# A change to a kernel

A Trainium2 kernel in Tile for eight cores. Each change is traced through the code before it is run; then its result is given, and at the end why.

## The reference

~~~python
import numpy as np
import jax
import jax.numpy as jnp
def _softmax(x, axis=-1):
    return jax.nn.softmax(x, axis=axis)
def _gelu(x):
    return jax.nn.gelu(x, approximate=True)
def _silu(x):
    return jax.nn.silu(x)
def _sigmoid(x):
    return jax.nn.sigmoid(x)
def _layernorm(x, axis=-1, eps=1e-5):
    m = jnp.mean(x, axis=axis, keepdims=True)
    v = jnp.var(x, axis=axis, keepdims=True)
    return (x - m) / jnp.sqrt(v + eps)
def _scatter_add(tgt, idx, src, axis=0):
    return tgt.at[idx].add(src)
def _segment_sum(src, seg, n):
    return jax.ops.segment_sum(src, seg, n)
kernel_name = 'mk_rec_standalone_d1_rec_c916c6'
def setup_float32(seed: int = 0):
    np.random.seed(seed)
    _w = jnp.asarray
    def _rec_inputs():
        import jax
        import jax.numpy as jnp
        _rk = jax.random.key(0)
        r_embedded_features = -0.000611745 + 1.00059 * jax.random.normal(jax.random.fold_in(_rk, 1), (1024, 39, 16), jnp.float32)
        return r_embedded_features
    r_embedded_features = _rec_inputs()
    def _L0_rec_setup():
        import jax, jax.numpy as jnp
        import numpy as np
        B, F0, D = (4096, 39, 16)
        CIN = [128, 128, 128]
        def _cin_layer(X0, Xi, W, b):
            H = W.shape[0]
            F0_, Fi = (X0.shape[1], Xi.shape[1])
            Wr = W.reshape(H, F0_, Fi)
            return jnp.einsum('hjk,bjd,bkd->bhd', Wr, X0, Xi) + b[None, :, None]
        key = jax.random.key(0)
        ks = jax.random.split(key, 4)
        x = jax.random.normal(ks[0], (B, F0, D), dtype=jnp.float32)
        fields = [F0] + CIN
        inp = {'embedded_features': x}
        for i in range(len(CIN)):
            cin = F0 * fields[i]
            cout = fields[i + 1]
            kw = jax.random.fold_in(ks[1], i)
            inp[f'W{i}'] = jax.random.normal(kw, (cout, cin), dtype=jnp.float32) / np.sqrt(cin)
            inp[f'b{i}'] = jnp.zeros((cout,), dtype=jnp.float32)
        return inp
    _L0_rec_all = _L0_rec_setup()
    _L0_rec_in = {k: v for k, v in _L0_rec_all.items() if k in ('W0', 'b0', 'W1', 'b1', 'W2', 'b2', )}
    del _L0_rec_all
    return {
        "r_embedded_features": r_embedded_features,
        "L0_rec_W0": _L0_rec_in["W0"],
        "L0_rec_b0": _L0_rec_in["b0"],
        "L0_rec_W1": _L0_rec_in["W1"],
        "L0_rec_b1": _L0_rec_in["b1"],
        "L0_rec_W2": _L0_rec_in["W2"],
        "L0_rec_b2": _L0_rec_in["b2"],
    }
def reference_float32(r_embedded_features, L0_rec_W0, L0_rec_b0, L0_rec_W1, L0_rec_b1, L0_rec_W2, L0_rec_b2):
    import jax
    import jax.numpy as jnp
    def _L0_rec_ref(embedded_features, W0, b0, W1, b1, W2, b2):
        import jax, jax.numpy as jnp
        import numpy as np
        B, F0, D = (4096, 39, 16)
        CIN = [128, 128, 128]
        def _cin_layer(X0, Xi, W, b):
            H = W.shape[0]
            F0_, Fi = (X0.shape[1], Xi.shape[1])
            Wr = W.reshape(H, F0_, Fi)
            return jnp.einsum('hjk,bjd,bkd->bhd', Wr, X0, Xi) + b[None, :, None]
        X0 = embedded_features
        Ws = [(W0, b0), (W1, b1), (W2, b2)]
        Xi = X0
        res = []
        for W, b in Ws:
            Xi = _cin_layer(X0, Xi, W, b)
            res.append(Xi.sum(axis=2))
        return jnp.concatenate(res, axis=1)
    y = _L0_rec_ref(r_embedded_features, L0_rec_W0, L0_rec_b0, L0_rec_W1, L0_rec_b1, L0_rec_W2, L0_rec_b2)
    return y
_drawn_inputs = setup_float32
def setup_float32(seed=0):
    import zlib
    import numpy as np
    out = dict(_drawn_inputs(seed))
    spreads = {'L0_rec_b0': (0.0, 0.1), 'L0_rec_b1': (0.0, 0.1), 'L0_rec_b2': (0.0, 0.1)}
    factors = {}
    for name, (base, spread) in spreads.items():
        noise = np.random.default_rng([zlib.crc32(name.encode()), seed]).standard_normal(out[name].shape)
        drawn = base * np.exp(spread * noise) if base else spread * noise
        out[name] = jnp.asarray(drawn.astype(out[name].dtype))
    for name, factor in factors.items():
        out[name] = (out[name] * factor).astype(out[name].dtype)
    return out
def setup_inputs():
    return {k: jnp.asarray(v).astype(jnp.bfloat16) for k, v in setup_float32(0).items()}
def reference(**inputs):
    out = reference_float32(**{k: v.astype(jnp.float32) for k, v in inputs.items()})
    return jax.tree.map(lambda v: v.astype(jnp.bfloat16), out)
~~~

## The kernel

This version passes the check below.

~~~python
from contextlib import ExitStack
import concourse.bass as bass
from concourse import mybir
from concourse.masks import make_identity
BF = mybir.dt.bfloat16
F32 = mybir.dt.float32
ACTF = mybir.ActivationFunctionType
MULT = mybir.AluOpType.mult
ADD = mybir.AluOpType.add
ET = mybir.EngineType
AXX = mybir.AxisListType.X
F = 39
D = 16
H = 128
P = 128
NB = [16, 32, 32, 32, 16]
NC = len(NB)
B0 = [sum(NB[:c]) for c in range(NC)]
BL = B0[-1]
XR = 59
def input_shard_spec():
    return {"r_embedded_features": (("core_a", "core_b", "hbm"), None, None),
            "L0_rec_W2": (("core_a", "core_b", "hbm"), None)}
def view(ap, dims, off=0, parts=None, p0=0):
    p = ap.ap[0]
    return bass.AP(ap.tensor, ap.offset + p0 * p[0] + off, [[p[0], parts or p[1]]] + [list(x) for x in dims])
def kernel(tc, ins, outs):
    nc = tc.nc
    x0 = ins["r_embedded_features"]
    w0, w1, w2 = (ins["L0_rec_W%d" % i] for i in range(3))
    b0, b1, b2 = (ins["L0_rec_b%d" % i] for i in range(3))
    out = outs[0]
    with (
        tc.tile_pool(name="const", bufs=1) as cst,
        tc.tile_pool(name="zp", bufs=4) as zp,
        tc.tile_pool(name="bp", bufs=2) as bp,
        tc.tile_pool(name="ps", bufs=2, space=bass.MemoryType.PSUM) as ps,
        tc.tile_pool(name="ps1", bufs=1, space=bass.MemoryType.PSUM) as ps1,
        tc.tile_pool(name="dr", bufs=1, space=bass.MemoryType.DRAM) as dr,
        ExitStack() as ms,
    ):
        ms.enter_context(tc.manual_schedule(engines={ET.PE, ET.DVE, ET.Activation, ET.SP, ET.Pool}))
        def ctile(shape, dt, name):
            return cst.tile(shape, dt, name=name)
        wb = ctile([P, 58, F], BF, "wb")
        w1n = bp.tile([P, F * H], BF, name="w1n", tag="wn", bufs=1)
        bb = ctile([P, 3], BF, "bb")
        w0v = w0[:, :].rearrange("h (j k) -> h j k", j=F)
        def load_w1(a, b):
            nc.sync.dma_start(out=w1n[:, a * H:b * H], in_=w1[:, a * H:b * H])
        xt0 = ctile([P, 256], BF, "xt0")
        xs = dr.tile([XR, 2048], BF, name="xs")
        x0v = x0[:, :, :].rearrange("b j d -> j b d")
        def load_x(dst, r0, r1, ba, bb_):
            nc.sync.dma_start(out=dst[r0:r1, ba * D:bb_ * D].rearrange("p (b d) -> p b d", d=D),
                              in_=x0v[r0 % F:r0 % F + r1 - r0, ba:bb_, :])
        nc.vector.memset(xt0[64:P, :], 0.0)
        load_x(xt0, 0, F, 0, NB[0])
        load_x(xt0, F, 64, 0, NB[0])
        nc.sync.dma_start(out=wb[:, 0:F, :], in_=w0v)
        nc.sync.dma_start(out=wb[:, F:58, :], in_=w0v[:, 0:58 - F, :])
        load_w1(36, 39)
        load_w1(0, 4)
        e1_ = B0[2]
        load_x(xs, 0, F, 0, e1_)
        load_x(xs, F, XR, NB[0], e1_)
        ident = ctile([P, P], BF, "ident")
        make_identity(nc, ident[:])
        load_w1(4, 12)
        for i, b in enumerate((b0, b1, b2)):
            nc.sync.dma_start(out=bb[:, i:i + 1], in_=b[:].unsqueeze(1))
        b1x = ctile([P, H], BF, "b1x")
        b2w = ctile([P, H], BF, "b2w")
        def load_bx(t, bias):
            v = bias[:]
            nc.sync.dma_start(out=t[:], in_=bass.AP(v.tensor, v.offset, [[0, P], [1, H]]))
        load_bx(b1x, b1)
        load_w1(12, 20)
        wz = ctile([P, 512], BF, "wz")
        nc.vector.memset(wz[:], 0.0)
        def warm(k, n=512):
            wp = ps1.tile([P, 512], F32, name="wp", tag="acc1")
            for _ in range(k):
                nc.tensor.matmul(wp[:, 0:n], lhsT=wz[:, 0:P], rhs=wz[:, 0:n], start=True, stop=True)
        warm(5)
        idd = ctile([P, 59], BF, "idd")
        nc.vector.tensor_copy(out=idd[:, 0:F], in_=ident[:, 0:F])
        nc.vector.tensor_copy(out=idd[:, F:59], in_=ident[:, 0:59 - F])
        sel = ctile([P, 8, 3, F], BF, "sel")
        nc.vector.tensor_copy(out=sel[:, 7, :, :], in_=view(ident[:], [[0, 3], [1, F]]))
        nc.vector.tensor_copy(out=sel[:, 0:7, :, :], in_=view(idd[:], [[3, 7], [1, 3], [1, F]]))
        rsel = ctile([P, 4, 4, 32], BF, "rsel")
        mask = ctile([P, 8], F32, "mask")
        mask2 = ctile([P, 2], F32, "mask2")
        xq = ctile([P, 16, 48], BF, "xq")
        e1 = ctile([P, P], BF, "e1")
        e16 = ctile([P, P], BF, "e16")
        bf = ctile([P, 3], F32, "bf")
        b2x = ctile([P, 1], F32, "b2x")
        for r in range(4):
            nc.scalar.copy(out=rsel[:, r, :, :], in_=view(ident[:], [[0, 4], [4, 32]], r))
        for t, val in ((e1, 1.0), (e16, float(D))):
            nc.gpsimd.memset(t[:], 0.0)
            nc.gpsimd.memset(t[0:1, :], val)
        def small_consts():
            nc.vector.tensor_reduce(out=mask[:], in_=ident[:].rearrange("p (b d) -> p b d", d=D), axis=AXX, op=ADD)
            nc.vector.tensor_reduce(out=mask2[:], in_=mask[:].rearrange("p (q e) -> p e q", e=2), axis=AXX, op=ADD)
            with nc.allow_low_precision("sum of one 1 and three 0"):
                nc.vector.tensor_reduce(out=qsum[:], in_=ident[:].rearrange("p (g b) -> p b g", b=32), axis=AXX, op=ADD)
            nc.vector.tensor_scalar_mul(out=b2x[:], in0=bf[:, 2:3], scalar1=16.0)
        wa = ctile([P, F, 58], BF, "wa")
        nc.gpsimd.tensor_copy(out=wa[:, :, F:58], in_=wb[:, 0:F, 0:58 - F])
        nc.gpsimd.tensor_copy(out=wa[:, 33:F, 0:F], in_=wb[:, 33:F, :])
        ws = ctile([P, 7, 3, F], BF, "ws")
        w0t = ctile([117, 7, H], BF, "w0t")
        def w0_add(eng, a, b):
            ns = 3 if b < 7 else 2
            eng.tensor_tensor(out=ws[:, a:b, 0:ns, :], in0=view(wa[:], [[3, b - a], [1, ns], [59, F]], 3 * a),
                                    in1=view(wb[:], [[3 * F, b - a], [F, ns], [F + 1, F]], 3 * F * a), op=ADD)
        def w0_tr():
            for a, b in ((0, 4), (4, 7)):
                tpw = ps1.tile([117, b - a, H], BF, name="tpw", tag="res") if a == 0 else \
                    ps.tile([117, b - a, H], BF, name="tpw", tag="t")
                for t in range(a, b):
                    m = 117 if t < 6 else 78
                    nc.tensor.transpose(tpw[0:m, t - a, :], view(ws[:], [[1, m]], t * 117), ident[:])
                if a == 0:
                    nc.scalar.copy(out=w0t[:, 0:4, :], in_=tpw[:])
                else:
                    nc.scalar.copy(out=w0t[:, 4:6, :], in_=tpw[:, 0:2, :])
                    nc.scalar.copy(out=w0t[0:78, 6, :], in_=tpw[0:78, 2, :])
        ar = ctile([117, 2048], BF, "ar")
        xsv = xs[:, :]
        XW = xsv.ap[0][0]
        def xsrc(dims, off):
            return bass.AP(xsv.tensor, xsv.offset + off, [list(x) for x in dims])
        def load_bt(c, bt=None, sa=0, sb=3):
            n, o = NB[c] * D, B0[c] * D
            if bt is None:
                bt = bp.tile([117, 7, n], BF, name="bt", tag="bt")
                nc.sync.dma_start(out=ar[:, o:o + n], in_=xsrc([[0, 3], [XW, F], [1, n]], o))
            for s in range(sa, sb):
                nt = 7 if s < 2 else 6
                nc.sync.dma_start(out=bt[s * F:(s + 1) * F, 0:nt, :], in_=xsrc([[XW, F], [3 * XW, nt], [1, n]], o + s * XW))
            return bt
        def load_xr_nat(c, xr=None):
            n, o = NB[c] * D, B0[c] * D
            xr = xr or bp.tile([P, 12, n], BF, name="xr", tag="xr")
            nc.sync.dma_start(out=xr[:, 9:12, :], in_=xsrc([[0, 128], [XW, 3], [1, n]], o + 36 * XW))
            return xr
        def load_xg(c, xr, g, eng=None):
            n, o = NB[c] * D, B0[c] * D
            (eng or nc.sync).dma_start(out=xr[:, g, :], in_=xsrc([[XW, 4], [0, 32], [1, n]], o + 4 * g * XW))
        def load_xr(c, xr, ga, gb, eng=None, js=range(4)):
            n, o = NB[c] * D, B0[c] * D
            for j in js:
                (eng or nc.sync).dma_start(out=xr[32 * j:32 * j + 32, ga:gb, :],
                                           in_=xsrc([[0, 32], [4 * XW, gb - ga], [1, n]], o + (4 * ga + j) * XW))
        w1t = ctile([P, F, H], BF, "w1t")
        w2t = ctile([P, F, H], BF, "w2t")
        w2m = ctile([P, 624], BF, "w2m")
        def w2_load():
            nc.sync.dma_start_transpose(out=w2m[:].rearrange("p (j k) -> p j k", k=16), in_=w2[:, :])
        def w2_share():
            return gather(w2m[:], 624, "w2g")
        def w2_place(w2g, b):
            a, e = 8 * b, min(8 * b + 8, F)
            nc.scalar.copy(out=view(w2t[:], [[H, e - a], [16, 8], [1, 16]], a * H),
                           in_=view(w2g[:], [[16, e - a], [624, 8], [1, 16]], a * 16))
        def prep_w(dst, i0, srcs, eng=0, defer=None):
            for q in range(0, len(srcs), 8):
                n = min(8, len(srcs) - q)
                tpw = ps.tile([P, 8, H], BF, name="tpw2", tag="t")
                for i in range(n):
                    nc.tensor.transpose(tpw[:, i, :], srcs[q + i], ident[:])
                if defer is not None:
                    defer.append(lambda tpw=tpw, q=q, n=n: (nc.vector.tensor_copy if eng else nc.scalar.copy)(
                        out=dst[:, i0 + q:i0 + q + n, :], in_=tpw[:, 0:n, :]))
                elif eng:
                    nc.vector.tensor_copy(out=dst[:, i0 + q:i0 + q + n, :], in_=tpw[:, 0:n, :])
                else:
                    nc.scalar.copy(out=dst[:, i0 + q:i0 + q + n, :], in_=tpw[:, 0:n, :])
        def w1g(g):
            return [view(w1n[:], [[4, 128]], 4 * g * H + r) for r in range(4)]
        x1 = ctile([P, 2048], BF, "x1")
        def l1_mm(acc, z, m, a, b, last=6):
            for t in range(a, b):
                nc.tensor.matmul(acc[:], lhsT=w0t[0:m, t, :], rhs=z[0:m, t - a, :], start=(t == 0), stop=(t == last))
        def rep_x1(c):
            n, o = NB[c] * D, B0[c] * D
            xk = bp.tile([P, 4, n], BF, name="xk", tag="xk")
            for r in range(4):
                rp = ps.tile([P, n], F32, name="rp", tag="g" if r < 2 else "t")
                nc.tensor.matmul(rp[:], lhsT=view(rsel[:], [[1, 128]], r * 128), rhs=x1[:, o:o + n], start=True, stop=True)
                nc.scalar.copy(out=xk[:, r, :], in_=rp[:])
            return xk
        def x1_evac(c, acc):
            n, o = NB[c] * D, B0[c] * D
            nc.scalar.activation(out=x1[:, o:o + n], in_=acc[:], func=ACTF.Identity, bias=bf[:, 0:1])
        nps = []
        def l1_first():
            n = NB[0] * D
            ap_ = ps.tile([117, n], F32, name="selp", tag="g")
            nc.tensor.matmul(ap_[:], lhsT=view(sel[:], [[1, 117]], 7 * 117), rhs=xt0[:], start=True, stop=True)
            nc.scalar.copy(out=ar[:, 0:n], in_=ap_[:])
            nc.scalar.copy(out=wa[:, 0:33, 0:F], in_=wb[:, 0:33, :])
            for g in range(3):
                load_xg(0, xr[0], g)
            load_w1(20, 28)
            zs = []
            bqs = []
            for q in range(4):
                a, b = 2 * q, min(2 * q + 2, 7)
                m = 117 if b < 7 else 78
                bq = ps.tile([117, 2, n], F32, name="selp", tag=("acc2", "g")[q % 2])
                for t in range(a, b):
                    nc.tensor.matmul(bq[0:m, t - a, :], lhsT=view(sel[:], [[1, m]], t * 117), rhs=xt0[:],
                                     start=True, stop=True)
                bqs.append((bq, m, a, b))
            for q in (0, 1, 3, 2):
                bq, m, a, b = bqs[q]
                if q == 2:
                    nc.vector.memset(view(wb[:], [[F + 1, F]]), 0.0)
                    w0_add(nc.vector, 0, 4)
                    w0_add(nc.vector, 4, 6)
                    w0_add(nc.vector, 6, 7)
                    load_xr(0, xr[0], 3, 9, nc.gpsimd)
                z = ctile([117, 2, n], BF, "z0%d" % q)
                nc.vector.tensor_tensor(out=z[0:m, 0:b - a, :], in0=bq[0:m, 0:b - a, :],
                                        in1=view(ar[:], [[0, b - a], [1, n]], 0, parts=m), op=MULT)
                zs.append((z, m, a, b))
            warm(3)
            prep_w(w1t, 36, [view(w1n[:], [[1, 128]], j * H) for j in (36, 37, 38)])
            late = []
            prep_w(w1t, 0, w1g(0), 1, late)
            w0_tr()
            nc.vector.tensor_copy(out=bf[:], in_=bb[:])
            late.pop()()
            np0 = ps.tile([P, 2, n], F32, name="np0", tag="acc2")
            for i in range(2):
                nc.tensor.matmul(np0[:, i, :], lhsT=view(ident[:], [[0, 128]], 36 + i),
                                 rhs=xt0[:], start=True, stop=True)
            acc = ps1.tile([P, n], F32, name="acc1", tag="acc1")
            for z, m, a, b in zs:
                l1_mm(acc, z, m, a, b, 5)
            x1_evac(0, acc)
            np1 = ps.tile([P, n], F32, name="np1", tag="t")
            nc.tensor.matmul(np1[:], lhsT=view(ident[:], [[0, 128]], 38), rhs=xt0[:], start=True, stop=True)
            tp12 = ps.tile([P, 8, H], BF, name="tpw2", tag="t")
            for i, w in enumerate(w1g(1) + w1g(2)):
                nc.tensor.transpose(tp12[:, i, :], w, ident[:])
            zn = zp.tile([P, 3, n], BF, name="zs", tag="zs", bufs=4)
            nc.vector.tensor_tensor(out=zn[:, 0:2, :], in0=np0[:], in1=view(x1[:], [[0, 2], [1, n]], 0), op=MULT)
            nc.vector.tensor_tensor(out=zn[:, 2, :], in0=np1[:], in1=x1[:, 0:n], op=MULT)
            xk = bp.tile([P, 4, n], BF, name="xk", tag="xk")
            for h in range(2):
                rp = ps.tile([P, 2, n], F32, name="rp", tag="g")
                for r in range(2):
                    nc.tensor.matmul(rp[:, r, :], lhsT=view(rsel[:], [[1, 128]], (2 * h + r) * 128), rhs=x1[:, 0:n],
                                     start=True, stop=True)
                nc.scalar.copy(out=xk[:, 2 * h:2 * h + 2, :], in_=rp[:])
            nc.vector.tensor_copy(out=w1t[:, 4:8, :], in_=tp12[:, 0:4, :])
            nc.scalar.copy(out=w1t[:, 8:12, :], in_=tp12[:, 4:8, :])
            nps.append(zn)
            return xk
        def l1_z(c, bt, a, b, eng, tag):
            n, o = NB[c] * D, B0[c] * D
            m = 117 if b < 7 else 78
            z = zp.tile([P, b - a, n], BF, name="zl", **tag)
            eng.tensor_tensor(out=z[0:m, :, :], in0=bt[0:m, a:b, :],
                              in1=view(ar[:], [[0, b - a], [1, n]], o, parts=m), op=MULT)
            return z
        def layer1(c, bt, mid=None, z7=None):
            n, o = NB[c] * D, B0[c] * D
            acc = ps1.tile([P, n], F32, name="acc1", tag="acc1")
            for a, b in ((0, 2), (2, 4), (4, 6), (6, 7)) if c == 1 else ((0, 3), (3, 6), (6, 7)):
                m = 117 if b < 7 else 78
                z = z7 if b == 7 and z7 else l1_z(c, bt, a, b, nc.vector, dict(tag="z"))
                l1_mm(acc, z, m, a, b)
            x1_evac(c, acc)
            if c == 1:
                return None
            xd = dr.tile([P, n], BF, name="xd%d" % c)
            nc.sync.dma_start(out=xd[:, :], in_=x1[:, o:o + n])
            if mid:
                mid()
            xk = bp.tile([P, 4, n], BF, name="xk", tag="xk")
            xdv = xd[:, :]
            def rd(r0, r1):
                nc.sync.dma_start(out=xk[:, r0:r1, :], in_=bass.AP(
                    xdv.tensor, xdv.offset + r0 * n, [[0, 4], [4 * n, 32], [1, (r1 - r0) * n]]))
            if c == 2:
                rd(0, 1)
                load_xr(2, xr[2], 5, 9)
                rd(1, 4)
            elif c == 3:
                rd(0, 1)
                rd(1, 4)
            else:
                rd(0, 4)
            return xk
        x2t = ctile([P, 16, P], BF, "x2t")
        G = ctile([P, 40, P], BF, "G")
        G4 = ctile([P, 40, 32], BF, "G4")
        qsum = ctile([P, 32], BF, "qsum")
        def l2_acc(c):
            n, ng = NB[c] * D, NB[c] // 8
            if c == NC - 1:
                accs = [ps.tile([P, H], F32, name="acc2", tag="acc2")[:], ps1.tile([P, H], F32, name="acc2b", tag="acc1")[:]]
                nc.tensor.matmul(accs[1], lhsT=e1[:], rhs=b1x[:], start=True, stop=False)
                return accs
            acc = ps.tile([P, n], F32, name="acc2", tag="acc2")
            return [acc[:, i * H:(i + 1) * H] for i in range(ng)] + [acc[:]]
        def l2_mm(c, acc, k, z, stop, groups=None):
            ng = NB[c] // 8
            for i in groups or range(ng):
                nc.tensor.matmul(acc[i], lhsT=z[:, i * H:(i + 1) * H], rhs=w1t[:, k, :],
                                 start=(i == 0 and k == (0 if c == 1 else 36)),
                                 stop=stop and (i == ng - 1 or c == NC - 1))
        def nat_z(c, xr, eng):
            n, o = NB[c] * D, B0[c] * D
            if eng is nc.vector:
                z = zp.tile([P, 3, n], BF, name="zs", tag="zs", bufs=4)
                eng.tensor_tensor(out=z[:], in0=xr[:, 9:12, :], in1=view(x1[:], [[0, 3], [1, n]], o), op=MULT)
            else:
                z = zp.tile([P, 3, n], BF, name="nz", tag="nz", bufs=1)
                for i in range(3):
                    eng.tensor_tensor(out=z[:, i, :], in0=xr[:, 9 + i, :], in1=x1[:, o:o + n], op=MULT)
            return z
        def l2_nat(c, acc, z):
            for i in range(3):
                l2_mm(c, acc, 36 + i, z[:, i, :], False)
        def l2_uz(c, xr, xk, r, ga, gb):
            n = NB[c] * D
            z = zp.tile([P, gb - ga, n], BF, name="z", tag="z")
            nc.vector.tensor_tensor(out=z[:], in0=xr[:, ga:gb, :], in1=view(xk[:], [[0, gb - ga], [1, n]], r * n), op=MULT)
            return z
        def l2_pz(c, xr, xk, r, g):
            n = NB[c] * D
            z = zp.tile([P, n], BF, name="pz", tag="pz", bufs=2)
            nc.gpsimd.tensor_tensor(out=z[:], in0=xr[:, g, :], in1=xk[:, r, :], op=MULT)
            return z
        def l2_unit(c, acc, xr, xk, r, ga, gb, last=False, z=None, pz=None):
            if z is None:
                z = l2_uz(c, xr, xk, r, ga, gb - 1 if pz else gb)
            if pz:
                for g in range(ga, gb):
                    l2_mm(c, acc, 4 * g + r, pz if g == gb - 1 else z[:, g - ga, :], last and g == gb - 1)
                return
            if last and c == NC - 1:
                for i in range(NB[c] // 8):
                    for g in range(ga, gb):
                        l2_mm(c, acc, 4 * g + r, z[:, g - ga, :], g == gb - 1, [i])
            else:
                for g in range(ga, gb):
                    l2_mm(c, acc, 4 * g + r, z[:, g - ga, :], last and g == gb - 1)
        def l2_gz(c, xr, xk, g, pool=False):
            n = NB[c] * D
            if pool:
                z = zp.tile([P, 4, n], BF, name="pg", tag="pg", bufs=1)
                for r in range(4):
                    nc.gpsimd.tensor_tensor(out=z[:, r, :], in0=xk[:, r, :], in1=xr[:, g, :], op=MULT)
                return z
            z = zp.tile([P, 4, n], BF, name="zs", tag="zs", bufs=4)
            nc.vector.tensor_tensor(out=z[:], in0=xk[:], in1=view(xr[:], [[0, 4], [1, n]], g * n), op=MULT)
            return z
        def l2_g(c, acc, xr, xk, g, last=False, z=None):
            if z is None:
                z = l2_gz(c, xr, xk, g)
            for r in range(4):
                l2_mm(c, acc, 4 * g + r, z[:, r, :], last and r == 3)
        def l2_end(c, acc):
            t0 = B0[c] // 8
            nt = NB[c] // 8
            if c == NC - 1:
                nc.vector.tensor_tensor(out=x2t[:, t0, :], in0=acc[0], in1=b1x[:], op=ADD)
                nc.scalar.copy(out=x2t[:, t0 + 1, :], in_=acc[1])
            elif c in (0, NC - 2):
                nc.vector.tensor_tensor(out=x2t[:, t0:t0 + nt, :], in0=acc[-1], in1=view(b1x[:], [[0, nt], [1, H]]), op=ADD)
            else:
                raw = zp.tile([P, nt, H], F32, name="raw", tag="raw", bufs=1)
                nc.scalar.copy(out=raw[:], in_=acc[-1].rearrange("p (t k) -> p t k", k=H))
                nc.gpsimd.tensor_tensor(out=x2t[:, t0:t0 + nt, :], in0=raw[:], in1=view(b1x[:], [[0, nt], [1, H]]), op=ADD)
        bd = ctile([P, 16, 2, 40], BF, "bd")
        def prep_bd(a, b_):
            for b in range(a, b_):
                nc.scalar.activation(out=bd[:, :, b, :], in_=xq[:, :, 0:40], func=ACTF.Copy, scale=mask2[:, b:b + 1])
        def gram_g(c):
            nt, t0 = NB[c] // 8, B0[c] // 8
            gps = [ps.tile([P, nt, 2, 40], F32, name="gp", tag=("g", "t")[i % 2]) for i in range(4)]
            for t in range(nt):
                for i in range(4):
                    nc.tensor.matmul(gps[i][:, t, :, :], lhsT=x2t[32 * i:32 * i + 32, t0 + t, :],
                                     rhs=bd[32 * i:32 * i + 32, t0 + t, :, :], start=True, stop=True)
            for i in range(4):
                dst = view(G[:], [[8, nt], [1, 2], [P, 40]], B0[c] + 2 * i)
                if c == NC - 1:
                    dst = view(G4[:], [[8, nt], [1, 2], [32, 40]], 2 * i)
                if c == NC - 1 and i % 2 == 1 or c == NC - 2 and i == 3:
                    pend.append((dst, gps[i]))
                else:
                    nc.scalar.copy(out=dst, in_=gps[i][:])
        def gram_last(c):
            t0 = B0[c] // 8
            for t in range(NB[c] // 8):
                if t == 0:
                    gps = [ps.tile([P, 2, 40], F32, name="gp", tag=("g", "t")[i % 2]) for i in range(4)]
                else:
                    gps = [(ps if i < 2 else ps1).tile([P, 2, 40], F32, name="gp", tag=("acc2", "acc2", "res", "acc1")[i])
                           for i in range(4)]
                for i in range(4):
                    nc.tensor.matmul(gps[i][:], lhsT=x2t[32 * i:32 * i + 32, t0 + t, :],
                                     rhs=bd[32 * i:32 * i + 32, t0 + t, :, :], start=True, stop=True)
                for i in range(4):
                    (nc.scalar.copy if i % 2 == 0 else nc.vector.tensor_copy)(
                        out=view(G4[:], [[1, 2], [32, 40]], 8 * t + 2 * i), in_=gps[i][:])
        pend = []
        def flush():
            for dst, gp in pend:
                nc.vector.tensor_copy(out=dst, in_=gp[:])
            pend.clear()
        r0s = ctile([P, P], BF, "r0s")
        r0t = ctile([P, 48, D - 2], F32, "r0t")
        def r0_sum(a, b):
            v = x1[:, a * D:b * D].rearrange("p (b d) -> p b d", d=D)
            w = D // 2
            while w:
                t = r0s[:, a:b].unsqueeze(2) if w == 1 else r0t[:, 0:b - a, D - 2 * w:D - w]
                nc.gpsimd.tensor_tensor(out=t, in0=v[:, :, 0:w], in1=v[:, :, w:2 * w], op=ADD)
                v, w = t, w // 2
        def gather(src, w, name):
            every = ctile([src.shape[0], 8, w], BF, name)
            with tc.collective(replica_groups=[list(range(8))], shared_outs=[every[:]], sems=1) as cc:
                (recv,) = cc.sems
                inc = cc.remote_dma_broadcast_einops(every[:], src, remote_sem=recv, repeat="R p f -> S p R f")
                cc.wait_inc(recv, inc, acquire=[every[:]])
            return every
        outv = out[:, :].rearrange("(r b) h -> b r h", r=8)
        xr = {0: bp.tile([P, 12, NB[0] * D], BF, name="xr", tag="xr")}
        xk = {0: l1_first()}
        bt = load_bt(1)
        load_w1(28, 36)
        xr[1] = bp.tile([P, 12, NB[1] * D], BF, name="xr", tag="xr")
        load_x(xs, 0, F, e1_, B0[3])
        load_x(xs, F, XR, e1_, B0[3])
        load_xr(1, xr[1], 0, 6)
        load_xr_nat(1, xr[1])
        load_xr(1, xr[1], 6, 9)
        acc = l2_acc(0)
        for i in range(3):
            l2_mm(0, acc, 36 + i, nps[0][:, i, :], False)
        prep_w(w1t, 12, w1g(3) + w1g(4))
        n0 = NB[0] * D
        for h in range(2):
            z = zp.tile([P, 2, n0], BF, name="zh", tag="zh", bufs=2)
            nc.vector.tensor_tensor(out=z[:], in0=xk[0][:, 2 * h:2 * h + 2, :], in1=view(xr[0][:], [[0, 2], [1, n0]]), op=MULT)
            for r in range(2):
                l2_mm(0, acc, 2 * h + r, z[:, r, :], False)
        prep_w(w1t, 20, w1g(5) + w1g(6))
        l2_g(0, acc, xr[0], xk[0], 1)
        l2_g(0, acc, xr[0], xk[0], 2)
        l2_g(0, acc, xr[0], xk[0], 3)
        l2_g(0, acc, xr[0], xk[0], 5)
        l2_g(0, acc, xr[0], xk[0], 4, z=l2_gz(0, xr[0], xk[0], 4, True))
        z6_ = l2_gz(0, xr[0], xk[0], 6)
        for r in range(2):
            l2_mm(0, acc, 24 + r, z6_[:, r, :], False)
        layer1(1, bt)
        prep_w(w1t, 28, w1g(7))
        late8 = []
        prep_w(w1t, 32, w1g(8), 1, late8)
        bts = {2: load_bt(2)}
        load_x(xs, F, 48, 0, NB[0])
        load_x(xs, 0, F, B0[3], P)
        load_x(xs, F, XR, B0[3], P)
        for r in range(2, 4):
            l2_mm(0, acc, 24 + r, z6_[:, r, :], False)
        z7_, z8_ = l2_gz(0, xr[0], xk[0], 7), l2_gz(0, xr[0], xk[0], 8)
        late8.pop()()
        xk[1] = rep_x1(1)
        l2_g(0, acc, xr[0], xk[0], 7, z=z7_)
        l2_g(0, acc, xr[0], xk[0], 8, True, z=z8_)
        small_consts()
        prev = acc
        nc.scalar.dma_start_transpose(out=xq[:], in_=xs[0:48, :])
        nc.gpsimd.memset(G4[:, :, NB[-1]:32], 0.0)
        for c in range(1, NC):
            acc = l2_acc(c)
            def unit(u):
                if c == 3 and u == 0:
                    l2_unit(c, acc, xr[c], xk[c], u, 0, 4)
                    l2_unit(c, acc, xr[c], xk[c], u, 4, 9, pz=pzs[u])
                elif c == 3:
                    l2_unit(c, acc, xr[c], xk[c], u, 0, 9, u == 3, pz=pzs[u])
                elif c <= 2:
                    l2_unit(c, acc, xr[c], xk[c], u, 0, 5)
                    l2_unit(c, acc, xr[c], xk[c], u, 5, 9, u == 3, pz=pzs.get(u))
                else:
                    l2_unit(c, acc, xr[c], xk[c], u, 0, 9, u == 3)
            if c == NC - 1:
                rb = ctile([BL, 2, H], BF, "rb")
            elif c == 1:
                pz5 = [l2_pz(c, xr[c], xk[c], u, 5) for u in range(2)]
                nz1 = nat_z(c, xr[c], nc.gpsimd)
            if c + 1 < NC:
                z7 = l1_z(c + 1, bts[c + 1], 6, 7, nc.gpsimd, dict(tag="z7", bufs=1))
                if c == 2:
                    r0_sum(0, B0[2])
                if c == 3:
                    w2g = w2_share()
                    pzs = [l2_pz(c, xr[c], xk[c], u, 8) for u in range(2)]
            if c > 1:
                if c < NC - 1:
                    l2_end(c - 1, prev)
                l2_nat(c, acc, nz)
            if c + 1 < NC:
                xr[c + 1] = load_xr_nat(c + 1)
                if c == 1:
                    load_xr(c + 1, xr[c + 1], 0, 3)
                    bts[3] = load_bt(3, None, 0, 2)
                else:
                    load_xr(c + 1, xr[c + 1], 0, 9)
            if c == 1:
                pzs = {u: l2_pz(c, xr[c], xk[c], u, 8) for u in (2, 3)}
            def mid():
                if c == 1:
                    load_bt(3, bts[3], 2, 3)
                    load_xr(2, xr[2], 3, 5)
                elif c + 2 < NC:
                    bts[c + 2] = load_bt(c + 2)
            if c == 1:
                for ga in (0, 3, 6):
                    l2_unit(c, acc, xr[c], xk[c], 0, ga, ga + 3, pz=pz5[0] if ga == 3 else None)
                l2_unit(c, acc, xr[c], xk[c], 1, 0, 3)
                l2_unit(c, acc, xr[c], xk[c], 1, 3, 6, pz=pz5[1])
                l2_unit(c, acc, xr[c], xk[c], 1, 6, 9)
            if c + 1 < NC:
                xk[c + 1] = layer1(c + 1, bts[c + 1], mid, z7)
                if c == 1:
                    w2_load()
                    load_bx(b2w, b2)
            if c + 1 < NC:
                if c > 1:
                    r0_sum(B0[c], B0[c + 1])
                nz = nat_z(c + 1, xr[c + 1], nc.gpsimd)
                if c == 2:
                    pzs = {3: l2_pz(c, xr[c], xk[c], 3, 8)}
            if c > 1:
                unit(0)
            if c == 1:
                l2_nat(c, acc, nz1)
            if c == NC - 1:
                r0p = ps1.tile([P, H], BF, name="r0p", tag="res")
                nc.tensor.transpose(r0p[:], r0s[:], ident[:])
                r0 = ctile([P, H], BF, "r0")
                nc.scalar.copy(out=r0[:], in_=r0p[:])
                ea = gather(r0[:], H, "ea")
                nc.sync.dma_start(out=outv[:, :, 0:H], in_=ea[:])
                zu1 = l2_uz(c, xr[c], xk[c], 1, 0, 9)
                l2_end(c - 1, prev)
                gram_g(c - 1)
                l2_unit(c, acc, xr[c], xk[c], 1, 0, 9, z=zu1)
            elif c > 1:
                gram_g(c - 1)
                unit(1)
                if c == 3:
                    pzs += [l2_pz(c, xr[c], xk[c], u, 8) for u in range(2, 4)]
                    r0_sum(BL, P)
            flush()
            if c == 2:
                pass
            if c == 3:
                pass
            if c == NC - 1:
                r2p = ps1.tile([P, BL], F32, name="r2p", tag="res")
                for j in range(F):
                    nc.tensor.matmul(r2p[:], lhsT=w2t[:, j, :], rhs=G[:, j, 0:BL], start=(j == 0), stop=(j == F - 1))
                r2s = ctile([P, BL], BF, "r2s")
                nc.scalar.activation(out=r2s[:], in_=r2p[:], func=ACTF.Identity, bias=b2x[:])
            if c == NC - 1:
                z = l2_uz(c, xr[c], xk[c], 2, 0, 9)
                for g in range(6):
                    l2_mm(c, acc, 4 * g + 2, z[:, g, :], False)
                r2q = ps.tile([BL, 2, H], BF, name="r2q", tag="g")
                nc.tensor.transpose(r2q[:, 0, :], G[:, 39, 0:BL], ident[:])
                nc.tensor.transpose(r2q[:, 1, :], r2s[:], ident[:])
                nc.scalar.copy(out=rb[:], in_=r2q[:])
                eb = gather(rb[:].rearrange("p l h -> p (l h)"), 2 * H, "eb")
                nc.sync.dma_start(out=outv[0:BL, :, H:3 * H], in_=eb[:])
                for g in range(6, 9):
                    l2_mm(c, acc, 4 * g + 2, z[:, g, :], False)
            else:
                unit(2)
            if c == NC - 2:
                for b in range(5):
                    w2_place(w2g, b)
            if c < NC - 1:
                unit(3)
                if c == 1:
                    l2_end(0, prev)
                    nc.vector.memset(xq[:, :, 39:40], 1.0)
                    prep_bd(0, 2)
                    gram_g(0)
            else:
                l2_unit(c, acc, xr[c], xk[c], 3, 0, 9, True)
                l2_end(c, acc)
            prev = acc
        c = NC - 1
        gram_last(c)
        nb = NB[c]
        rp = ps.tile([P, H], F32, name="rl", tag="t")
        for j in range(F):
            g = 32 * (j % 4)
            nc.tensor.matmul(rp[g:g + 32, :], lhsT=G4[:, j, :], rhs=w2t[:, j, :], start=(j < 4), stop=(j + 4 >= F))
        rc = ctile([P, H], BF, "rc")
        nc.scalar.copy(out=rc[:], in_=rp[:])
        fp = ps.tile([nb, 2, H], F32, name="fp", tag="g")
        nc.tensor.matmul(fp[:, 0, :], lhsT=G4[:, 39, 0:nb], rhs=ident[:], start=True, stop=True)
        nc.tensor.matmul(fp[:, 1, :], lhsT=e16[:, 0:nb], rhs=b2w[:], start=True, stop=False)
        nc.tensor.matmul(fp[:, 1, :], lhsT=qsum[:, 0:nb], rhs=rc[:], start=False, stop=True)
        rl = ctile([nb, 2, H], BF, "rl2")
        nc.scalar.copy(out=rl[:], in_=fp[:])
        ec = gather(rl[:].rearrange("p l h -> p (l h)"), 2 * H, "ec")
        nc.sync.dma_start(out=outv[BL:P, :, H:3 * H], in_=ec[:])
~~~

## The check

Each version is built for the chip and then run in the instruction-level simulator with its race detector on. The run must end, and the outputs must be finite and agree with the reference within bounds. A version can fail by a data race, a semaphore race, a deadlock, NaN or inf, wrong values, a read of memory that it has not written, or a refusal by the build. The simulator fills memory that was never written with NaN and refuses most reads of bytes that still belong to an earlier tile. Tile gives a tile its slot at its first write; tiles of one tag take their slots in the order in which the code first writes them, while other ready work may be reordered; a deadlock over slots is found when the kernel is built.

## Change 1, to the kernel above

~~~diff
--- before.py
+++ after.py
@@ -273,10 +273,10 @@
         def layer1(c, bt, mid=None, z7=None):
             n, o = NB[c] * D, B0[c] * D
             acc = ps1.tile([P, n], F32, name="acc1", tag="acc1")
-            for a, b in ((0, 2), (2, 4), (4, 6), (6, 7)) if c == 1 else ((0, 3), (3, 6), (6, 7)):
+            for a, b in ((0, 2), (2, 4), (6, 7), (4, 6)) if c == 1 else ((0, 3), (3, 6), (6, 7)):
                 m = 117 if b < 7 else 78
                 z = z7 if b == 7 and z7 else l1_z(c, bt, a, b, nc.vector, dict(tag="z"))
-                l1_mm(acc, z, m, a, b)
+                l1_mm(acc, z, m, a, b, 5 if c == 1 else 6)
             x1_evac(c, acc)
             if c == 1:
                 return None
@@ -463,9 +463,9 @@
         l2_g(0, acc, xr[0], xk[0], 5)
         l2_g(0, acc, xr[0], xk[0], 4, z=l2_gz(0, xr[0], xk[0], 4, True))
         z6_ = l2_gz(0, xr[0], xk[0], 6)
-        for r in range(2):
+        for r in range(1):
             l2_mm(0, acc, 24 + r, z6_[:, r, :], False)
-        layer1(1, bt)
+        layer1(1, bt, None, l1_z(1, bt, 6, 7, nc.gpsimd, dict(tag="z7", bufs=1)))
         prep_w(w1t, 28, w1g(7))
         late8 = []
         prep_w(w1t, 32, w1g(8), 1, late8)
@@ -473,7 +473,7 @@
         load_x(xs, F, 48, 0, NB[0])
         load_x(xs, 0, F, B0[3], P)
         load_x(xs, F, XR, B0[3], P)
-        for r in range(2, 4):
+        for r in range(1, 4):
             l2_mm(0, acc, 24 + r, z6_[:, r, :], False)
         z7_, z8_ = l2_gz(0, xr[0], xk[0], 7), l2_gz(0, xr[0], xk[0], 8)
         late8.pop()()
@@ -483,7 +483,6 @@
         small_consts()
         prev = acc
         nc.scalar.dma_start_transpose(out=xq[:], in_=xs[0:48, :])
-        nc.gpsimd.memset(G4[:, :, NB[-1]:32], 0.0)
         for c in range(1, NC):
             acc = l2_acc(c)
             def unit(u):
@@ -506,6 +505,7 @@
                 z7 = l1_z(c + 1, bts[c + 1], 6, 7, nc.gpsimd, dict(tag="z7", bufs=1))
                 if c == 2:
                     r0_sum(0, B0[2])
+                    nc.gpsimd.memset(G4[:, :, NB[-1]:32], 0.0)
                 if c == 3:
                     w2g = w2_share()
                     pzs = [l2_pz(c, xr[c], xk[c], u, 8) for u in range(2)]
@@ -529,9 +529,10 @@
                 elif c + 2 < NC:
                     bts[c + 2] = load_bt(c + 2)
             if c == 1:
-                for ga in (0, 3, 6):
-                    l2_unit(c, acc, xr[c], xk[c], 0, ga, ga + 3, pz=pz5[0] if ga == 3 else None)
+                l2_unit(c, acc, xr[c], xk[c], 0, 0, 3)
+                l2_unit(c, acc, xr[c], xk[c], 0, 3, 6, pz=pz5[0])
                 l2_unit(c, acc, xr[c], xk[c], 1, 0, 3)
+                l2_unit(c, acc, xr[c], xk[c], 0, 6, 9)
                 l2_unit(c, acc, xr[c], xk[c], 1, 3, 6, pz=pz5[1])
                 l2_unit(c, acc, xr[c], xk[c], 1, 6, 9)
             if c + 1 < NC:
@@ -614,11 +615,12 @@
             nc.tensor.matmul(rp[g:g + 32, :], lhsT=G4[:, j, :], rhs=w2t[:, j, :], start=(j < 4), stop=(j + 4 >= F))
         rc = ctile([P, H], BF, "rc")
         nc.scalar.copy(out=rc[:], in_=rp[:])
-        fp = ps.tile([nb, 2, H], F32, name="fp", tag="g")
-        nc.tensor.matmul(fp[:, 0, :], lhsT=G4[:, 39, 0:nb], rhs=ident[:], start=True, stop=True)
-        nc.tensor.matmul(fp[:, 1, :], lhsT=e16[:, 0:nb], rhs=b2w[:], start=True, stop=False)
-        nc.tensor.matmul(fp[:, 1, :], lhsT=qsum[:, 0:nb], rhs=rc[:], start=False, stop=True)
+        fps = [ps.tile([nb, H], F32, name="fp", tag="g") for _ in range(2)]
         rl = ctile([nb, 2, H], BF, "rl2")
-        nc.scalar.copy(out=rl[:], in_=fp[:])
+        nc.tensor.matmul(fps[0][:], lhsT=G4[:, 0, 0:nb], rhs=ident[:], start=True, stop=True)
+        nc.tensor.matmul(fps[1][:], lhsT=e16[:, 0:nb], rhs=b2w[:], start=True, stop=False)
+        nc.vector.tensor_copy(out=rl[:, 0, :], in_=fps[0][:])
+        nc.tensor.matmul(fps[1][:], lhsT=qsum[:, 0:nb], rhs=rc[:], start=False, stop=True)
+        nc.scalar.copy(out=rl[:, 1, :], in_=fps[1][:])
         ec = gather(rl[:].rearrange("p l h -> p (l h)"), 2 * H, "ec")
         nc.sync.dma_start(out=outv[BL:P, :, H:3 * H], in_=ec[:])
~~~

### Trace

**Step 1. Hunks in order.**
- `layer1`: for `c == 1` the slices become `(0,2),(2,4),(6,7),(4,6)`, and `l1_mm` gets last 5 there, else 6. PSUM tag `acc1`, pool tags `z`, `z7`.
- `range(2)` becomes `range(1)` for `z6_`. `layer1(1, ...)` now receives a Pool-made z with tag `z7`, bufs 1.
- The later loop becomes `range(1, 4)`. It reads `z6_` (tag `zs`).
- The memset of `G4[:, :, 16:32]` leaves the place before the loop.
- It reappears on Pool inside the loop at `c == 2`.
- `c == 1` units: unit 1's slice 0..3 now stands before unit 0's slice 6..9. Tags `z`, `pz`.
- Tail: `fp` splits into two `[16,128]` tiles with tag `g`. The first matmul's lhsT goes from `G4[:, 39, 0:nb]` to `G4[:, 0, 0:nb]`. `rl` half 0 is now copied by VectorE, half 1 by ScalarE.

**Step 2. Accumulation of `layer1(1)`.** `l1_mm` uses `start=(t == 0), stop=(t == last)`. The trips are t = 0,1; 2,3; 6; 4,5. Start falls at t=0 and stop at t=5, the last issued. For (6,7) the code sets m=78, and `z[0:m, t - a, :]` has index 0, inside a `[P,1,512]` tile. `w0t[0:78, 6, :]` is written by `w0_tr`, inside `l1_first`, before this. For c = 2..4, last is 6 with slice (6,7) at the end. The seven terms each occur once, so the sum stands.

**Step 3. The new Pool tile.** Does `l1_z(1, bt, 6, 7, nc.gpsimd, ...)` read ready bytes? It reads `bt[0:78, 6:7, :]` and `ar[0:78, 256:768]`. `load_bt(1)` writes both: for s=0 and s=1, nt=7, which covers partitions 0..77 of index 6, and `ar` takes all 117 partitions at offset 256. All operands are in SBUF, legal for GpSimd, and both inputs start at partition 0.

Does the tag `z7` with one slot stick? The second z7, for c+1=2, waits for the matmul at t=6 of `layer1(1)`. That matmul is earlier on PE and depends on Pool only through the first z7. On Pool the first z7 follows `l2_gz(0, ..., 4, True)`, whose inputs are `xk[0]` and `xr[0]`, loaded before, and whose slot `pg` is fresh. No cycle comes out of this. The slot size stays 512 bf16 columns.

**Step 4. `z6_` split.** r=0 is issued before `layer1`, r=1,2,3 after; so k=24 and then 25, 26, 27, each once. Slots of `zs`, bufs 4: zn, g1, g2, g3, then g5 over zn, `z6_` over g1, `z7_` over g2, `z8_` over g3. The reads of g2 and g3 are earlier on PE, so `z7_` and `z8_` need nothing from the moved matmul. The next `zs` tile would reuse the slot of g5, also read earlier. The group in `acc` began at k=36 with `i==0`, and its stop is at k=35, still last.

**Step 5. The moved memset.** Who zeroes `G4[:, :, 16:32]` before `lhsT=G4[:, j, :]` reads 32 columns? The branch `if c + 1 < NC` with `if c == 2` runs once. It precedes `gram_last` in code, and Tile tracks the write. `gram_last` writes columns `8 * t + 2 * i` plus 0 or 1, that is 0..15, so the two regions do not overlap. `gram_g` uses G4 only at c == NC-1, and its last call is c = 3. Every column is written before the read.

**Step 6. Unit order at c = 1.** `start=(i == 0 and k == 0)`: the first trip is unit 0, g=0, k=0, i=0. It clears the bits over the whole 2 KiB bank, and the other three groups then overwrite where the bit is clear, as the Trainium skill's PSUM page states for `first_mm`. The order afterwards is r=0 g 0..2, r=0 g 3..5 with `pz5[0]` for g=5, r=1 g 0..2, r=0 g 6..8, r=1 g 3..5 with `pz5[1]`, r=1 g 6..8. All 18 values of (g, r) occur once.

Tag `pz` has 2 slots: `pzs` for u=2 waits for the last matmul on `pz5[0]`, and u=3 for `pz5[1]`. Those matmuls need no Pool work later than `pz5`. `z7` for layer 1 of c=2 stands before `pzs` on Pool, and `nz1` stands before that. So PE can reach both releases. The `z` tag still sees the same six tiles, consumed on PE in their write order on DVE, so the slots turn over.

**Step 7. PSUM of the tail.** Tags `g`, `t`, `acc2` at 2 each make 6 banks, with `acc1` and `res` 8. The two `fps` tiles are 512 bytes per partition, one bank each, and tag `g` has two slots. Their earlier holders are `gps[0]` and `gps[2]` of `gram_last` at t=0, both evacuated by `nc.scalar.copy`, which needs only matmuls already issued. `fps[0]` is written first and `fps[1]` second, as in the list.

VectorE reads `fps[0]` while PE writes `fps[1]`: two live tiles, so different banks. The group in `fps[1]` is start at `e16`/`b2w`, stop at `qsum`/`rc`. `rl` is bf16 in SBUF; its two halves are disjoint, and `gather` reads both after both writes are tracked. No conflict arises here.

**Step 8. The index in `G4`.** Does `G4[:, 0, 0:nb]` hold what `rl[:, 0, :]` should carry? In `gram_last`, `out` is `view(G4[:], [[1, 2], [32, 40]], 8 * t + 2 * i)`, so the middle index of G4 is the column of `bd`. `prep_bd` makes `bd` from `xq[:, :, 0:40]`. `xq` is the transpose of `xs[0:48, :]`, so column j is field j. Then `nc.vector.memset(xq[:, :, 39:40], 1.0)` makes column 39 all ones, and it alone.

So `G4[h, 39, b]` is the sum over d of x2[b,h,d], the second layer's `Xi.sum(axis=2)`. `G4[h, 0, b]` is the sum over d of x2[b,h,d] · x0[b,0,d], a different number. Column 0 is not ones: no changed line rewrites `xq`, and `G[:, 39, 0:BL]` for the other rows still uses 39.

Where does it land? `rl[:, 0, :]` goes through `ec` to `outv[BL:P, :, H:3 * H]`, columns 128..255 of the final 16 local rows of each core (BL = 112). That makes 16 × 8 = 128 of 1024 rows and 128 of 384 columns. The bytes are finite and written; field 0 is normally distributed, so the replaced values are unrelated to the reference, not a small rounding error.

**Step 9. Weighing.** The reorders, the moved memset, the Pool z7 and the split `fp` all close on printed lines. The index change is certain on every schedule: the build and the run should finish cleanly, with no NaN, and one twenty-fourth of the output should be the field-0 product instead of the plain sum. The forecast is a comparison failure with finite wrong values.

Verdict before the run: it gives wrong values (chance of passing: 3 in 100).

### Result

The version gave wrong values.

~~~text
AssertionError: relative error 2.717320e-01 > 2e-2
assert 0.27173199002541004 < 0.02
~~~

## Trying a fix

Step 8 already found this fault: `lhsT=G4[:, 0, 0:nb]` picks the field 0 product where the plain sum stands in column 39. The message's 2.717320e-01 against the bound 2e-2 fits its share: one twenty-fourth of the output replaced by unrelated finite values of larger or similar size.

~~~diff
--- before.py
+++ after.py
@@ -618,5 +618,5 @@
         fps = [ps.tile([nb, H], F32, name="fp", tag="g") for _ in range(2)]
         rl = ctile([nb, 2, H], BF, "rl2")
-        nc.tensor.matmul(fps[0][:], lhsT=G4[:, 0, 0:nb], rhs=ident[:], start=True, stop=True)
+        nc.tensor.matmul(fps[0][:], lhsT=G4[:, 39, 0:nb], rhs=ident[:], start=True, stop=True)
         nc.tensor.matmul(fps[1][:], lhsT=e16[:, 0:nb], rhs=b2w[:], start=True, stop=False)
         nc.vector.tensor_copy(out=rl[:, 0, :], in_=fps[0][:])
~~~

Column 39 of `xq` is all ones, so `G4[:, 39, 0:nb]` carries the sum over d again, and `rl[:, 0, :]` gets the second layer's result for the last 16 local rows. No tile, slot, bank or count changes. The remaining risk is a second fault in the reordered units, the Pool z7 or the moved memset that the wrong values hid; the run ended without a race report, which makes that unlikely. Chance of passing: 95 in 100.

The patched version passed the check.

The pass confirms that index 0 in place of 39 in the `fps[0]` matmul was the only fault the check met; the version was not run on a chip. The patch cures it by restoring the right operand column and gives up nothing of the change: the reordered units, the Pool z7, the moved memset and the split `fp` stay. They passed together, and none was tested alone. The other printed read of this sum, `G[:, 39, 0:BL]`, already uses 39.

## Why change 1 failed

The rule comes from the code: `nc.vector.memset(xq[:, :, 39:40], 1.0)` makes the ones column, and `prep_bd` carries its index into the middle axis of `G` and `G4`, so a plain sum over d is read at 39 and nowhere else. Before the change both reads used that index. A chip would be harmed too, since the printed arithmetic itself computes another quantity; no chip run is shown here.

The trace in hindsight. The forecast before the change was run was right. Step 8 decided it and holds: it traced the middle index of `G4` back through `bd` to `xq` and found the ones only at column 39. Its counts recompute: BL is 112, 16 × 8 rows, and 128/1024 × 128/384 is one twenty-fourth. Step 3's "depends on Pool only through the first z7" is too narrow, since `w0t` descends from the Pool copies into `wa` and PE also passes the matmuls on the Pool-made tile of `l2_gz(0, xr[0], xk[0], 4, True)`; all of that stands earlier on Pool, so no cycle follows. The patched version differs from the failing one by this one index and passes. For the simulator that settles the doubts closed in steps 2 to 7: the stop at t=5, the Pool z7, the `z6_` split, the moved memset, the unit order and the split `fps` banks.

To carry over. When a change rewrites a matmul while splitting its output tile, check each index against what fills that axis; here index 39 of `G4` holds sums against the ones column of `bd`, and the indices 0 to 38 hold sums against the fields.
